# A change to a kernel

A Trainium2 kernel in Tile for eight cores. Each change is traced through the code before it is run; then its result is given, and at the end why.

## The inputs

From the reference program:

~~~python
kernel_name = 'mk_prb_d1_jaxref_r4_c28868'
~~~

The reference program's inputs, by name, type and shape, before any split over the cores:

~~~text
L0_attn_x: bfloat16 [4, 512, 512]
L0_attn_Wq: bfloat16 [512, 512]
L0_attn_bq: bfloat16 [512]
L0_attn_Wk: bfloat16 [512, 512]
L0_attn_bk: bfloat16 [512]
L0_attn_Wv: bfloat16 [512, 512]
L0_attn_bv: bfloat16 [512]
L0_attn_Wo: bfloat16 [512, 512]
L0_attn_bo: bfloat16 [512]
L0_ffn_gate_cp: bfloat16 [8134]
L0_ffn_up_cp: bfloat16 [8134]
L0_ffn_down_cp: bfloat16 [8134]
~~~

## The kernel

This version passes the check below.

~~~python
import numpy as np
import ml_dtypes
import concourse.bass as bass
from concourse import mybir
from concourse.libnrt import ArmIdentity, get_dma_mask_from_physical
BF = mybir.dt.bfloat16
F32 = mybir.dt.float32
I32 = mybir.dt.int32
AF = mybir.ActivationFunctionType
OP = mybir.AluOpType
ET = mybir.EngineType
AX = mybir.AxisListType
NCTRL = 8134
NB, BQ, NTAP = 52, 20, 6
KR = BQ * NTAP
XW = 1024
PADL = 16
SAFE = 60.0
QS = float(1.0 / np.sqrt(32.0))
GROUPS = [list(range(8))]
UNITS = {4: (0, 0, 4), 5: (0, 4, 8), 6: (1, 0, 4), 7: (1, 4, 6), 8: (1, 6, 8)}
NARM = 128
KOFF = [0, 512, 896, 1152]
def input_shard_spec():
    return {
        "L0_attn_x": (("core_b", "hbm"), None, None),
        "L0_attn_Wq": (None, "core_a"),
        "L0_attn_Wk": (None, "core_a"),
        "L0_attn_Wv": (None, "core_a"),
        "L0_attn_Wo": ("core_a", None),
        "L0_attn_bq": ("core_a",),
        "L0_attn_bk": ("core_a",),
        "L0_attn_bv": ("core_a",),
    }
def _xq(ql):
    return (ql // 140) * 139 + ql % 140
def _spline_tables():
    n = 2048 * 512
    t = np.linspace(0.0, NCTRL - 1.0, n, dtype=np.float64)
    i = np.clip(np.floor(t).astype(np.int64), 0, NCTRL - 2)
    f = (t - i).astype(np.float32).astype(np.float64)
    f2, f3 = f * f, f * f * f
    co = np.stack([0.5 * (-f + 2 * f2 - f3), 0.5 * (2 - 5 * f2 + 3 * f3),
                   0.5 * (f + 4 * f2 - 3 * f3), 0.5 * (-f2 + f3)])
    idx = np.stack([np.clip(i + k, 0, NCTRL - 1) for k in (-1, 0, 1, 2)])
    nt = np.zeros((8, BQ, NTAP, NB, 128), np.float64)
    base = []
    ql = np.arange(1024)
    x = _xq(ql)
    pp = np.arange(128)
    for c in range(8):
        s = (1024 * c + ql)[:, None] * 128 + pp[None, :]
        ix = idx[:, s] - x[None, :, None]
        lo = int(ix.min())
        assert ix.max() - lo < NTAP, (c, lo, ix.max())
        base.append(lo)
        for k in range(4):
            np.add.at(nt, (c, (ql % BQ)[:, None], ix[k] - lo, (ql // BQ)[:, None], pp[None, :]), co[k][s])
    assert min(base) + PADL >= 0
    assert max(base) + NTAP + XW <= NCTRL + PADL
    return nt.reshape(8, KR, NB * 128).astype(ml_dtypes.bfloat16), base
SLOPE = 2.0 ** (-0.5 * (np.arange(16) + 1))
def _attn_tables():
    out = np.zeros((8, 128, 40), np.float32)
    for c in range(8):
        half = c // 4
        for g in range(2):
            for qt in range(4):
                for h in range(4):
                    out[c, :, g * 16 + qt * 4 + h] = SLOPE[half * 8 + g * 4 + h] * (384 - 128 * qt)
        out[c, :, 32] = 1.0 / 16 if half else 1.0
        for h in range(4):
            out[c, 32 * h, 36 + h] = 1.0
    return out
def _bf(a):
    return np.asarray(a, np.float32).astype(ml_dtypes.bfloat16)
def _shift_tables():
    out = np.zeros((8, 128, 2, 512), ml_dtypes.bfloat16)
    q = np.arange(512)
    for c in range(8):
        for g in range(2):
            for h in range(4):
                sl = SLOPE[c // 4 * 8 + g * 4 + h]
                hi = _bf(sl)
                lo = _bf(sl - np.float32(hi))
                o = out[c, 32 * h:32 * h + 32, g]
                o[0] = _bf(-sl * (q - 511.0))
                for r in range(1, 16):
                    o[r] = _bf((q % 128) // 8 == r - 1)
                o[16] = o[18] = hi
                o[17] = o[19] = lo
    return out
def _aug_tables():
    out = np.zeros((32, 4, 2, 128), np.float32)
    k = np.arange(128)
    out[0] = 1.0
    for r in range(1, 16):
        out[r, :, 0, :] = np.where(k >= 8 * r, -30000.0, 0.0)
    for kt in range(4):
        out[16:18, kt] = 128.0 * kt - 512.0
        out[18:20, kt] = k + 1.0
    return np.tile(_bf(out), (4, 1, 1, 1))
def _const_tables():
    out = np.zeros((128, 128 + BQ * 2 + 128 + 32), np.float32)
    out[:, 0:128] = np.eye(128)
    for r in range(KR):
        out[r, 128 + r // NTAP] = 1.0
        out[r, 128 + BQ + r // NTAP] = 0.5
    out[:, 168:296] = 1.0
    a = np.arange(128)
    out[:, 296:328] = a[:, None] // 32 == np.arange(32)[None, :] % 4
    return _bf(out)
def kernel(tc, ins, outs):
    nc = tc.nc
    x_d = ins["L0_attn_x"]
    wq_d, wk_d, wv_d, wo_d = (ins["L0_attn_W" + s] for s in "qkvo")
    bq_d, bk_d, bv_d, bo_d = (ins["L0_attn_b" + s] for s in "qkvo")
    cps = [ins["L0_ffn_%s_cp" % s] for s in ("gate", "up", "down")]
    out_d = outs[0].rearrange("b s d -> (b s) d")
    nt_np, base = _spline_tables()
    NTD = nc.inline_tensor(nt_np, name="spline_nt")
    ATD = nc.inline_tensor(_attn_tables(), name="attn_tab")
    STD = nc.inline_tensor(_shift_tables(), name="shift_tab")
    GTD = nc.inline_tensor(_aug_tables(), name="aug_tab")
    CTD = nc.inline_tensor(_const_tables(), name="const_tab")
    for c in range(8):
        assert (c * 65066 + 883) // 64 == base[c] + PADL
    sb = tc.sbuf_pool(name="sb", bufs=1)
    psF = tc.psum_pool(name="psF", bufs=2)
    psC = tc.psum_pool(name="psC", bufs=2)
    dr = tc.tile_pool(name="dr", bufs=1, space=bass.MemoryType.DRAM)
    wk = tc.sbuf_pool(name="wkp", bufs=3)
    with sb as sb, psF as psF, psC as psC, dr as dr, wk as wkp, tc.manual_schedule():
        phase = {}
        def open_banks(bufs):
            if phase:
                phase["cm"].__exit__(None, None, None)
            phase["cm"] = tc.psum_pool(name="psA%d" % len(phase), bufs=bufs)
            phase["pool"] = phase["cm"].__enter__()
            phase[len(phase)] = None
        def bank1(name):
            return phase["pool"].tile([128, 512], F32, name=name, tag="A")
        def bank4(name):
            return phase["pool"].tile([128, 4, 512], F32, name=name, tag="A")
        def bankF(name):
            return psF.tile([128, 512], F32, name=name, tag="F")
        def bankC(name):
            return psC.tile([128, 512], F32, name=name, tag="C")
        cpad = dr.tile([2 * PADL + 3 * NCTRL], BF, name="cpad")
        def cpd(w):
            return dict(out=cpad[PADL + w * NCTRL:PADL + (w + 1) * NCTRL].rearrange("(a b) -> a b", a=14), in_=cps[w][:].rearrange("(a b) -> a b", a=14))
        warm = sb.tile([128, 512], BF, name="warm")
        nc.vector.memset(warm[:], 0.0)
        x_sb = sb.tile([128, 4, 512], BF, name="x_sb")
        xr = x_d[0].rearrange("(t p) f -> p t f", p=128)
        wsb = {}
        for nm_, d in (("q", wq_d), ("k", wk_d), ("v", wv_d)):
            wsb[nm_] = sb.tile([128, 4, 256], BF, name="w" + nm_)
        actw = sb.tile([128, 2], F32, name="actw")
        eps = sb.tile([128, 1], F32, name="eps")
        nc.vector.memset(eps[:], 1e-5)
        for t in range(4):
            (nc.scalar if t % 2 else nc.sync).dma_start(out=x_sb[:, t, :], in_=xr[:, t, :])
        nc.scalar.activation(actw[:, 0:1], warm[:, 0:1], AF.Sqrt)
        for w in range(3):
            nc.gpsimd.dma_start(**cpd(w))
        ends, pads = cpad[0:PADL], cps[0][0:PADL]
        nc.scalar.dma_start(out=bass.AP(tensor=ends.tensor, offset=ends.offset, ap=[[PADL + 3 * NCTRL, 2], [1, PADL]]),
                            in_=bass.AP(tensor=pads.tensor, offset=pads.offset, ap=[[0, 2], [1, PADL]]))
        ct = sb.tile([128, 328], BF, name="ct")
        nc.sync.dma_start(out=ct[:], in_=CTD[:])
        ident, rmask, rmaskh, ones = ct[:, 0:128], ct[0:KR, 128:148], ct[0:KR, 148:168], ct[:, 168:296]
        hsel = ct[:, 296:328]
        pid = nc.sync.partition_id()
        bqk = sb.tile([128, 4], BF, name="bqk")
        nc.scalar.dma_start(out=wsb["q"][:], in_=wq_d[:].rearrange("(c p) n -> p c n", p=128))
        cpx = sb.tile([KR, 3, XW], BF, name="cpx")
        off = nc.sync.snap((pid * 65066 + 883) // 64)
        nt = sb.tile([KR, NB, 128], BF, name="nt")
        def ntload(a, b):
            nc.sync.dma_start(out=nt[:, a:b, :].rearrange("p a b -> p (a b)"),
                              in_=NTD[bass.ds(pid, 1), :, a * 128:b * 128].rearrange("a p f -> (a p) f"))
        nc.sync.dma_start(out=wsb["k"][:], in_=wk_d[:].rearrange("(c p) n -> p c n", p=128))
        ntload(0, 16)
        nc.sync.dma_start(out=bqk[:, 0:2], in_=bq_d[:].rearrange("(g p) -> p g", p=128))
        nc.sync.dma_start(out=bqk[:, 2:4], in_=bk_d[:].rearrange("(g p) -> p g", p=128))
        srcw = cpad[bass.ds(off, 2 * NCTRL + XW)]
        for w in range(3):
            nc.sync.dma_start(out=cpx[:, w, :], in_=bass.AP(tensor=srcw.tensor, offset=srcw.offset + w * NCTRL, ap=[[0, BQ], [1, NTAP], [1, XW]]))
        ntload(16, 32)
        nc.sync.dma_start(out=wsb["v"][:], in_=wv_d[:].rearrange("(c p) n -> p c n", p=128))
        ntload(32, 52)
        at = sb.tile([128, 40], F32, name="at")
        nc.sync.dma_start(out=at[:], in_=ATD[bass.ds(pid, 1), :, :].rearrange("a p f -> (a p) f"))
        nm = sb.tile([128, 2, 512], BF, name="nm")
        nc.sync.dma_start(out=nm[:], in_=STD[bass.ds(pid, 1), :, :, :].rearrange("a p g f -> (a p) g f"))
        aug = sb.tile([128, 4, 2, 128], BF, name="aug")
        nc.sync.dma_start(out=aug[:], in_=GTD[:])
        bvb = sb.tile([128, 256], BF, name="bvb")
        nc.sync.dma_start(out=bvb[:], in_=bv_d[:].unsqueeze(0).to_broadcast([128, 256]))
        bob = sb.tile([128, 512], BF, name="bob")
        nc.sync.dma_start(out=bob[:], in_=bo_d[:].unsqueeze(0).to_broadcast([128, 512]))
        wo = sb.tile([128, 2, 512], BF, name="wo")
        nc.sync.dma_start(out=wo[:], in_=wo_d[:].rearrange("(g p) n -> p g n", p=128))
        pidv = nc.vector.partition_id()
        halfv = pidv // 4
        def warmup(n):
            wp = bankC("wp")
            for _ in range(n):
                nc.tensor.matmul(wp[:], lhsT=warm[:, 0:128], rhs=warm[:], start=True, stop=True)
        gu = [sb.tile([128, 2, 2, 4, 128], BF, name="gu%d" % i) for i in range(1, 4)]
        dw = sb.tile([128, 8, 512], BF, name="dw")
        rb = [sb.tile([128, 512], BF, name="rb%d" % i) for i in range(2)]
        ob = [[sb.tile([128, k, 256], BF, name="ob%d%d" % (i, k)) for k in (3, 4)] for i in range(4)]
        warmup(8)
        arms = {a.logical: a for a in (ArmIdentity(k, n=NARM) for k in range(NARM))}
        def mask(a, b):
            return get_dma_mask_from_physical(a.pa.phys, b.pa.phys)
        def bits(m):
            return bin(m).count("1")
        def send(arm, peer, dst, src, sem):
            cc.remote_dma(dst, src, remote_sem=sem, pid=peer.pa.pnc, routing_id=peer.pa.rid, dma_engine_mask=mask(arm, peer))
        bqf = sb.tile([128, 4], F32, name="bqf")
        st = sb.tile([128, 4, 6], F32, name="st")
        mv = sb.tile([128, 4, 2], F32, name="mv")
        ve = sb.tile([128, 4], F32, name="ve")
        rs = sb.tile([128, 4], F32, name="rs")
        xn = sb.tile([128, 4, 512], BF, name="xn")
        xnT = sb.tile([128, 4, 512], BF, name="xnT")
        def stats(t):
            nc.vector.bn_stats(st[:, t, :], x_sb[:, t, :])
        def aggr(t):
            nc.vector.bn_aggr(mv[:, t, :], st[:, t, :])
        def rstd(t):
            nc.scalar.activation(ve[:, t:t + 1], mv[:, t, 1:2], AF.Sqrt, bias=eps[:])
        def recs(t):
            nc.vector.reciprocal(rs[:, t:t + 1], ve[:, t:t + 1])
        def norm(t):
            nc.vector.tensor_scalar(xn[:, t, :], x_sb[:, t, :], mv[:, t, 0:1], rs[:, t:t + 1], op0=OP.subtract, op1=OP.mult)
        stats(0)
        aggr(0)
        rstd(0)
        stats(1)
        recs(0)
        norm(0)
        aggr(1)
        rstd(1)
        stats(2)
        recs(1)
        norm(1)
        aggr(2)
        rstd(2)
        stats(3)
        recs(2)
        norm(2)
        aggr(3)
        rstd(3)
        nc.vector.tensor_scalar(bqf[:, 0:2], bqk[:, 0:2], QS, None, op0=OP.mult)
        nc.vector.tensor_copy(bqf[:, 2:4], bqk[:, 2:4])
        recs(3)
        norm(3)
        def xpose(t):
            tp = psF.tile([128, 4, 128], BF, name="tp", tag="F")
            for c in range(4):
                nc.tensor.transpose(tp[:, c, :], xn[:, t, c * 128:(c + 1) * 128], ident)
            nc.scalar.copy(xnT[:, :, t * 128:(t + 1) * 128], tp[:])
        cc_cm = tc.collective(replica_groups=GROUPS, shared_outs=[t[:] for t in gu + [dw] + rb] + [o[:] for p in ob for o in p], sems=14)
        cc = cc_cm.__enter__()
        wt = sb.tile([128, 512], F32, name="wt")
        nc.gpsimd.iota(wt[:], pattern=[[1, 512]], base=-511, channel_multiplier=0, allow_small_or_imprecise_dtypes=True)
        nc.gpsimd.affine_select(wt[:, 384:512], wt[:, 384:512], pattern=[[-1, 128]], compare_op=OP.is_ge, fill=-3e7, base=0, channel_multiplier=1)
        qT = sb.tile([128, 2, 512], BF, name="qT")
        kT = sb.tile([128, 2, 512], BF, name="kT")
        v = sb.tile([128, 4, 256], BF, name="v")
        R = sb.tile([KR, NB, 3, BQ], BF, name="R")
        wgu = sb.tile([128, 2, 2, 4, 128], BF, name="wgu")
        wd8 = sb.tile([128, 2, 4, 512], BF, name="wd8")
        M = sb.tile([128, 2, 4, 4], F32, name="M")
        Mt = sb.tile([128, 4, 4, 32], BF, name="Mt")
        P = [sb.tile([128, 4, 1280], BF, name="P%d" % g) for g in range(2)]
        ctx = sb.tile([128, 2, 2, 2, 128], BF, name="ctx")
        pq = []
        def qq(t):
            if t == 0:
                pq.extend(bankC("pq") for _ in range(2))
            for g in range(2):
                for c in range(4):
                    nc.tensor.matmul(pq[g][:, t * 128:(t + 1) * 128], lhsT=wsb["q"][:, c, g * 128:(g + 1) * 128], rhs=xnT[:, c, t * 128:(t + 1) * 128],
                                     start=c == 0, stop=c == 3)
            if t == 3:
                for g in range(2):
                    nc.scalar.activation(qT[:, g, :], pq[g][:], AF.Identity, bias=bqf[:, g:g + 1], scale=QS)
        def kk(g):
            pk = bankF("pk")
            for c in range(4):
                nc.tensor.matmul(pk[:], lhsT=wsb["k"][:, c, g * 128:(g + 1) * 128], rhs=xnT[:, c, :], start=c == 0, stop=c == 3)
            nc.scalar.activation(kT[:, g, :], pk[:], AF.Identity, bias=bqf[:, 2 + g:3 + g])
        pvs = {}
        def vv(t):
            t2, tt = t // 2, t % 2
            if tt == 0:
                pvs[t2] = psC.tile([128, 2, 256], F32, name="pv", tag="C")
            for c in range(4):
                nc.tensor.matmul(pvs[t2][:, tt, :], lhsT=xnT[:, c, t * 128:(t + 1) * 128], rhs=wsb["v"][:, c, :], start=c == 0, stop=c == 3)
        def vev(t2):
            nc.vector.tensor_tensor(v[:, t2 * 2:t2 * 2 + 2, :], pvs[t2][:], bvb[:].unsqueeze(1).to_broadcast([128, 2, 256]), op=OP.add)
        def masks(w):
            m = rmaskh if w == 2 else rmask
            i0 = cpx[:, w, 0:973]
            i0 = bass.AP(tensor=i0.tensor, offset=i0.offset, ap=[list(i0.ap[0]), [139, 7], [20, 7], [1, 20]])
            nc.vector.tensor_tensor(R[:, 0:49, w, :].rearrange("p (g b) q -> p g b q", g=7), i0,
                                    m.unsqueeze(1).unsqueeze(1).to_broadcast([KR, 7, 7, BQ]), op=OP.mult)
            nc.vector.tensor_tensor(R[:, 49:51, w, :], cpx[:, w, 973:1013].rearrange("p (b q) -> p b q", b=2),
                                    m.unsqueeze(1).to_broadcast([KR, 2, BQ]), op=OP.mult)
            nc.vector.tensor_tensor(R[:, 51, w, 0:4], cpx[:, w, 1013:1017], m[:, 0:4], op=OP.mult)
        spl = {}
        def spline(bk):
            ps = spl[bk] = (bankF if bk == 4 else bank1)("ps")[:, 0:480].rearrange("p (w q) -> p w q", w=3)
            nq = 160 if bk < 6 else 64
            for b8 in range(8):
                b = bk * 8 + b8
                if b >= NB:
                    break
                m = min(BQ, nq - b8 * BQ)
                nc.tensor.matmul(ps[:, :, b8 * BQ:b8 * BQ + m], lhsT=nt[:, b, :], rhs=R[:, b, :, 0:m], start=True, stop=True)
        def splineg(bk, act):
            nq = 160 if bk < 6 else 64
            o0, no = bk * 40, nq // 4
            lo = o0
            while lo < o0 + no:
                hi = min(o0 + no, (lo // 128 + 1) * 128)
                dst, src = wgu[:, lo // 128, :, :, lo % 128:lo % 128 + hi - lo], spl[bk][:, 0:2, (lo - o0) * 4:(hi - o0) * 4].rearrange("p w (o c) -> p w c o", c=4)
                (nc.scalar.copy if act else nc.vector.tensor_copy)(dst, src)
                lo = hi
        def splined(bk):
            nq = 160 if bk < 6 else 64
            dst = wd8[:, :, 0, :].rearrange("p h (i o) -> p h i o", i=8)[:, :, :, bk * 10:bk * 10 + nq // 16]
            src = spl[bk][:, 2, 0:nq].rearrange("p (o h i) -> p h i o", h=2, i=8)
            nc.scalar.copy(dst, src)
        def smax(g, qt):
            kw = (qt + 1) * 128
            s2 = bank4("s2")
            for h in range(4):
                r = slice(32 * h, 32 * h + 32)
                nc.tensor.matmul(s2[:, h, 0:kw], lhsT=qT[r, g, qt * 128:qt * 128 + 128], rhs=kT[r, g, 0:kw], start=True, stop=True)
            for h in range(4):
                full = wkp.tile([128, 512], F32, name="full")
                nc.vector.scalar_tensor_tensor(full[:, 0:kw], wt[:, 512 - kw:512], float(SLOPE[g * 4 + h]), s2[:, h, 0:kw], op0=OP.mult, op1=OP.add)
                nc.vector.reduce_max(M[:, g, qt, h:h + 1], full[:, 0:kw], axis=AX.X)
        def nmx(g):
            nc.vector.memset(Mt[:], 0.0)
            nc.vector.tensor_tensor(Mt[:, :, :, 0], at[:, g * 16:g * 16 + 16].rearrange("p (a b) -> p a b", a=4), M[:, g], op=OP.subtract)
            tp = phase["pool"].tile([128, 4, 1024], BF, name="tpm", tag="A")[:, :, 0:128]
            for qt in range(4):
                nc.tensor.transpose(tp[:, qt, :], Mt[:, qt].rearrange("p a b -> p (a b)"), ident)
            for h in range(4):
                r = slice(32 * h, 32 * h + 1)
                nc.vector.tensor_copy(nm[r, g, :].rearrange("p (a b) -> p a b", a=4), tp[r])
        def sexp(g, kt):
            n = 512 - kt * 128
            s1 = bank4("s1")
            for h in range(4):
                r = slice(32 * h, 32 * h + 32)
                nc.tensor.matmul(s1[:, h, 0:n], lhsT=kT[r, g, kt * 128:kt * 128 + 128], rhs=qT[r, g, kt * 128:512], start=True, stop=False)
            for h in range(4):
                r = slice(32 * h, 32 * h + 32)
                nc.tensor.matmul(s1[:, h, 0:128], lhsT=aug[r, kt, 0, :], rhs=nm[r, g, kt * 128:kt * 128 + 128], start=False, stop=kt == 3)
            if kt < 3:
                for h in range(4):
                    r = slice(32 * h, 32 * h + 32)
                    nc.tensor.matmul(s1[:, h, 128:n], lhsT=aug[r, kt, 1, :], rhs=nm[r, g, kt * 128 + 128:512], start=False, stop=True)
            nc.scalar.activation(P[g][:, :, KOFF[kt]:KOFF[kt] + n], s1[:, :, 0:n], AF.Exp)
            dg = P[g][:, :, KOFF[kt]:KOFF[kt] + 128]
            nc.gpsimd.affine_select(dg, dg, pattern=[[0, 4], [1, 128]], compare_op=OP.is_ge, fill=0.0, base=0, channel_multiplier=-1)
        pcl = {}
        def av(g, kt):
            n = 512 - kt * 128
            if kt == 0:
                pcl[g] = (bankC("pc"), bankC("pl"))
            pc, pl = pcl[g]
            for h in range(4):
                r = slice(32 * h, 32 * h + 32)
                nc.tensor.matmul(pc[r, kt * 128:512], lhsT=v[:, kt, (g * 4 + h) * 32:(g * 4 + h) * 32 + 32], rhs=P[g][:, h, KOFF[kt]:KOFF[kt] + n],
                                 start=kt == 0, stop=kt == 3)
            for h in range(4):
                r = slice(32 * h, 32 * h + 32)
                nc.tensor.matmul(pl[r, kt * 128:512], lhsT=ones[:, 0:32], rhs=P[g][:, h, KOFF[kt]:KOFF[kt] + n], start=kt == 0, stop=kt == 3)
        rds = {}
        def recip(g):
            dt_ = sb.tile([128, 16, 32], F32, name="dt%d" % g)
            nc.vector.transpose(dt_[:].rearrange("p a b -> p (a b)"), pcl[g][1][:])
            rds[g] = dt_
        def recip2(g):
            dt_ = rds[g]
            rf = sb.tile([128, 16], F32, name="rf%d" % g)
            rds[g] = sb.tile([128, 512], F32, name="rd%d" % g)
            nc.vector.reciprocal(rf[:], dt_[:, :, 0])
            nc.vector.tensor_copy(dt_[:], rf[:].unsqueeze(2).to_broadcast([128, 16, 32]))
            nc.vector.transpose(rds[g][:], dt_[:].rearrange("p a b -> p (a b)"))
        def ctxo(g, half):
            po = halfv if half else 1 - halfv
            c = slice(half * 256, half * 256 + 256)
            nc.vector.tensor_tensor(ctx[:, g, :, bass.ds(po, 1), :].rearrange("p s a t -> p s (a t)"), pcl[g][0][:, c].rearrange("p (s t) -> p s t", s=2),
                                    rds[g][:, c].rearrange("p (s t) -> p s t", s=2), op=OP.mult)
        sq = sb.tile([128, 2, 2, 512], BF, name="sq")
        def square(eng, w, g):
            eng.tensor_tensor(sq[:, w, g, :], (qT, kT)[w][:, g, :], (qT, kT)[w][:, g, :], op=OP.mult)
        def norms():
            pn = bankF("pn")
            for i in range(4):
                w, g = i // 2, i % 2
                nc.tensor.matmul(pn[32 * i:32 * i + 32, :], lhsT=hsel, rhs=sq[:, w, g, :], start=True, stop=True)
            return pn
        def nmax(pn):
            mx = sb.tile([128, 1], BF, name="mx")
            nc.vector.reduce_max(mx[:], pn[:], axis=AX.X)
            return mx
        fq = {}
        def flag(pn, mx):
            nc.tensor.matmul(pn[0:1, 0:128], lhsT=mx[:], rhs=ident, start=True, stop=True)
            fq["row"] = sb.tile([1, 128], F32, name="row")
            nc.vector.tensor_copy(fq["row"][:], pn[0:1, 0:128])
        def flag2():
            bnd = sb.tile([1, 1], F32, name="bnd")
            jk = sb.tile([1, 64], F32, name="jk")
            row = fq["row"]
            nc.vector.tensor_tensor_reduce(out=jk[:], in0=row[:, 0:64], in1=row[:, 64:128], scale=1.0, scalar=0.0, op0=OP.mult, op1=OP.max, accum_out=bnd[:])
            fl = sb.tile([1, 1], I32, name="fl")
            nc.vector.tensor_scalar(fl[:], bnd[:], SAFE * SAFE, None, op0=OP.is_gt)
            return fl
        def true_max(fl):
            unsafe = nc.values_load(fl[0:1, 0:1], engines=(ET.PE, ET.DVE))
            with tc.If(unsafe == 1, preferred_fallthrough_block=False):
                for g in range(2):
                    for qt in range(4):
                        smax(g, qt)
                    nmx(g)
        def sendgu():
            for arm in tc.SwitchCoreId([ET.Pool], n=NARM):
                for i in range(1, 4):
                    peer = arms[arm.logical ^ i]
                    send(arm, peer, gu[i - 1][:], wgu[:], cc.sems[i - 1])
                for i in range(1, 4):
                    cc.wait_inc(cc.sems[i - 1], bits(mask(arms[arm.logical ^ i], arm)), acquire=[gu[i - 1][:]])
        v8 = wd8[:].rearrange("p h d (u v f) -> p h d u v f", u=2, v=2)
        def spread(d):
            if d == 1:
                for e in range(2):
                    nc.gpsimd.tensor_copy(v8[:, :, 1, :, e], v8[:, :, 0, :, 1 - e])
            else:
                for e in range(2):
                    nc.gpsimd.tensor_copy(v8[:, :, d, e], v8[:, :, d - 2, 1 - e])
        def senddw():
            inc = cc.remote_dma_broadcast_einops(dw[:], wd8[:].rearrange("p a b f -> p (a b) f"), remote_sem=cc.sems[3], rearrange="R p S f -> S p R f")
            cc.wait_inc(cc.sems[3], inc, acquire=[dw[:]])
        it_sb = sb.tile([128, 2, 8, 2, 128], BF, name="it_sb")
        xo = sb.tile([128, 4, 2, 2, 128], BF, name="xo")
        xb = sb.tile([128, 2, 512], F32, name="xb")
        its = {}
        def ffn(i, w):
            if i < 4:
                ks, rhs, dst = range(2 * i, 2 * i + 2), xo[:, :, 0].rearrange("p c a b -> p c (a b)"), it_sb[:, 0, 2 * i:2 * i + 2].rearrange("p k a b -> p k (a b)")
            else:
                po, a, b = UNITS[i]
                ks, rhs, dst = range(a, b), xo[:, :, 1, po], it_sb[:, 1, a:b, po]
            n = 256 if i < 4 else 128
            pt = psC.tile([128, len(ks), n], F32, name="pgu", tag="C") if i >= 7 and w == 1 else psF.tile([128, len(ks), n], F32, name="pgu", tag="F")
            for j, k in enumerate(ks):
                for c in range(4):
                    nc.tensor.matmul(pt[:, j, :], lhsT=(gu[k // 2 - 1] if k > 1 else wgu)[:, k % 2, w, c, :],
                                     rhs=rhs[:, c], start=c == 0, stop=c == 3)
            if w == 0:
                th = wkp.tile([128, len(ks), n], F32, name="th")
                nc.scalar.activation(th[:], pt[:], AF.Tanh, scale=0.5)
                sg = wkp.tile([128, len(ks), n], BF, name="sg")
                nc.vector.scalar_tensor_tensor(sg[:], th[:], 1.0, pt[:], op0=OP.add, op1=OP.mult)
                its[i] = sg
            else:
                nc.vector.tensor_tensor(dst, its[i][:], pt[:], op=OP.mult)
        part = sb.tile([128, 2, 512], BF, name="part")
        mine = [sb.tile([128, 512], BF, name="mine%d" % i) for i in range(2)]
        accs = {}
        def oproj(st_, po, lo=0, hi=512, start=False, stop=False):
            if start:
                accs[st_, po, lo] = bank1("acc")[:, 0:hi - lo]
            for g in range(2):
                nc.tensor.matmul(accs[st_, po, lo], lhsT=ctx[:, g, st_, po, :], rhs=wo[:, g, lo:hi], start=start and g == 0, stop=stop and g == 1)
        def down(st_, po, lo=0, hi=512, ks=range(8), start=False, stop=False):
            if start:
                accs[st_, po, lo] = bank1("acc")[:, 0:hi - lo]
            for k in ks:
                nc.tensor.matmul(accs[st_, po, lo], lhsT=it_sb[:, st_, k, po, :], rhs=dw[:, lo // 64:hi // 64, k * 64:(k + 1) * 64],
                                 start=start and k == ks[0], stop=stop and k == ks[-1])
        def pcopy(st_):
            nc.scalar.copy(part[:, st_, :], accs[st_, 0, 0])
        def addpart(st_):
            nc.vector.tensor_tensor(xb[:, st_, :], xb[:, st_, :], rb[st_][:], op=OP.add)
        def final(st_, lo, hi):
            nc.vector.tensor_tensor(mine[st_][:, lo:hi], accs[st_, 1, lo], xb[:, st_, lo:hi], op=OP.add)
        def exchange(parts, halves=()):
            for arm in tc.SwitchCoreId([ET.Pool], n=NARM):
                r = arm.logical % 8
                root, peer = arms[arm.logical - r], arms[arm.logical ^ 4]
                for n, s_, lo, hi in parts if r else ():
                    far = r // 4
                    send(arm, root, ob[n][far][:, r - (4 if far else 1), :], mine[s_][:, lo:hi], cc.sems[6 + 2 * n + far])
                for s_ in halves:
                    send(arm, peer, rb[s_][:], part[:, s_, :], cc.sems[4 + s_])
                for s_ in halves:
                    cc.wait_inc(cc.sems[4 + s_], bits(mask(peer, arm)), acquire=[rb[s_][:]])
                if r == 0:
                    for n, s_, lo, hi in parts:
                        for far, ks in ((0, range(1, 4)), (1, range(4, 8))):
                            cc.wait_inc(cc.sems[6 + 2 * n + far], sum(bits(mask(arms[arm.logical + k], root)) for k in ks), acquire=[ob[n][far][:]])
        def store(parts):
            with tc.If(pid == 0):
                for n, st_, lo, hi in parts:
                    dst = out_d.rearrange("(r t p) f -> p r t f", r=8, t=2)[:, :, st_, lo:hi]
                    nc.sync.dma_start(out=dst[:, 0], in_=mine[st_][:, lo:hi])
                for n, st_, lo, hi in parts:
                    dst = out_d.rearrange("(r t p) f -> p r t f", r=8, t=2)[:, :, st_, lo:hi]
                    nc.sync.dma_start(out=dst[:, 2:8:2], in_=ob[n][0][:])
                    nc.sync.dma_start(out=dst[:, 1:8:2], in_=ob[n][1][:])
        def xos(half):
            po = halfv if half else 1 - halfv
            nc.vector.tensor_copy(xo[:, :, :, bass.ds(po, 1), :].rearrange("p c s a t -> p c s (a t)"), xnT[:, :, half * 256:half * 256 + 256].rearrange("p c (s t) -> p c s t", s=2))
        def xbias():
            nc.vector.tensor_tensor(xb[:], x_sb[:, bass.ds(halfv * 2, 2), :], bob[:].unsqueeze(1).to_broadcast([128, 2, 512]), op=OP.add)
        open_banks(4)
        xpose(0)
        xpose(1)
        qq(0)
        xos(0)
        qq(1)
        xpose(2)
        xpose(3)
        qq(2)
        qq(3)
        for w in range(3):
            masks(w)
        kk(0)
        square(nc.gpsimd, 0, 1)
        nc.gpsimd.tensor_scalar(wt[:], wt[:], at[:, 32:33], None, op0=OP.mult)
        kk(1)
        square(nc.vector, 0, 0)
        xos(1)
        square(nc.vector, 1, 0)
        for bk in range(4):
            spline(bk)
        square(nc.vector, 1, 1)
        pn = norms()
        splineg(0, True)
        splined(0)
        splineg(1, False)
        splineg(2, True)
        splined(1)
        vv(0)
        mx = nmax(pn)
        nc.scalar.activation(actw[:, 1:2], warm[:, 0:1], AF.Exp)
        vv(1)
        flag(pn, mx)
        splineg(3, False)
        fl = flag2()
        vv(2)
        vv(3)
        for bk in (4, 5, 6):
            spline(bk)
        splineg(4, True)
        splined(2)
        splineg(5, True)
        splineg(6, True)
        sendgu()
        for bk in range(3, 7):
            splined(bk)
        open_banks(1)
        true_max(fl)
        vev(0)
        vev(1)
        spread(1)
        spread(2)
        sexp(0, 0)
        spread(3)
        ffn(0, 0)
        ffn(0, 1)
        sexp(0, 1)
        av(0, 0)
        ffn(1, 0)
        sexp(0, 2)
        av(0, 1)
        ffn(1, 1)
        sexp(0, 3)
        senddw()
        av(0, 2)
        ffn(4, 0)
        sexp(1, 0)
        av(0, 3)
        recip(0)
        ffn(4, 1)
        recip2(0)
        ffn(6, 0)
        ctxo(0, 0)
        ctxo(0, 1)
        sexp(1, 1)
        ffn(6, 1)
        ffn(2, 0)
        sexp(1, 2)
        av(1, 0)
        ffn(2, 1)
        sexp(1, 3)
        av(1, 1)
        ffn(3, 0)
        av(1, 2)
        av(1, 3)
        recip(1)
        ffn(3, 1)
        ffn(5, 0)
        ffn(5, 1)
        recip2(1)
        ctxo(1, 0)
        ctxo(1, 1)
        xbias()
        open_banks(4)
        down(0, 0, start=True)
        down(1, 0, start=True)
        oproj(0, 0, stop=True)
        pcopy(0)
        oproj(1, 0, stop=True)
        pcopy(1)
        exchange([], (0, 1))
        addpart(0)
        for lo, hi in ((0, 256), (256, 512)):
            oproj(0, 1, lo, hi, start=True)
            down(0, 1, lo, hi, stop=True)
            final(0, lo, hi)
        early = [(0, 0, 0, 256), (1, 0, 256, 512)]
        exchange(early)
        store(early)
        addpart(1)
        ffn(7, 0)
        ffn(7, 1)
        ffn(8, 0)
        ffn(8, 1)
        oproj(1, 1, 0, 256, start=True)
        down(1, 1, 0, 256, range(8), stop=True)
        oproj(1, 1, 256, 512, start=True)
        down(1, 1, 256, 512, range(8), stop=True)
        final(1, 0, 256)
        final(1, 256, 512)
        last = [(2, 1, 0, 256), (3, 1, 256, 512)]
        exchange(last)
        store(last)
        phase["cm"].__exit__(None, None, None)
        cc_cm.__exit__(None, None, None)
~~~

## The check

Each version is built for the chip and then run in the instruction-level simulator with its race detector on. The run must end, and the outputs must be finite and agree with the reference within bounds. A version can fail by a data race, a semaphore race, a deadlock, NaN or inf, wrong values, a read of memory that it has not written, or a refusal by the build. The simulator fills memory that was never written with NaN and refuses most reads of bytes that still belong to an earlier tile. Tile gives a tile its slot at its first write; tiles of one tag take their slots in the order in which the code first writes them, while other ready work may be reordered; a deadlock over slots is found when the kernel is built.

## Change 1, to the kernel above

~~~diff
--- before.py
+++ after.py
@@ -173,31 +173,31 @@
         hsel = ct[:, 296:328]
         pid = nc.sync.partition_id()
         bqk = sb.tile([128, 4], BF, name="bqk")
-        nc.scalar.dma_start(out=wsb["q"][:], in_=wq_d[:].rearrange("(c p) n -> p c n", p=128))
+        nc.gpsimd.dma_start(out=wsb["q"][:], in_=wq_d[:].rearrange("(c p) n -> p c n", p=128))
         cpx = sb.tile([KR, 3, XW], BF, name="cpx")
         off = nc.sync.snap((pid * 65066 + 883) // 64)
         nt = sb.tile([KR, NB, 128], BF, name="nt")
         def ntload(a, b):
             nc.sync.dma_start(out=nt[:, a:b, :].rearrange("p a b -> p (a b)"),
                               in_=NTD[bass.ds(pid, 1), :, a * 128:b * 128].rearrange("a p f -> (a p) f"))
+        bvb = sb.tile([128, 256], BF, name="bvb")
         nc.sync.dma_start(out=wsb["k"][:], in_=wk_d[:].rearrange("(c p) n -> p c n", p=128))
-        ntload(0, 16)
         nc.sync.dma_start(out=bqk[:, 0:2], in_=bq_d[:].rearrange("(g p) -> p g", p=128))
         nc.sync.dma_start(out=bqk[:, 2:4], in_=bk_d[:].rearrange("(g p) -> p g", p=128))
         srcw = cpad[bass.ds(off, 2 * NCTRL + XW)]
         for w in range(3):
             nc.sync.dma_start(out=cpx[:, w, :], in_=bass.AP(tensor=srcw.tensor, offset=srcw.offset + w * NCTRL, ap=[[0, BQ], [1, NTAP], [1, XW]]))
-        ntload(16, 32)
         nc.sync.dma_start(out=wsb["v"][:], in_=wv_d[:].rearrange("(c p) n -> p c n", p=128))
-        ntload(32, 52)
+        ntload(0, 24)
+        nc.sync.dma_start(out=bvb[:], in_=bv_d[:].unsqueeze(0).to_broadcast([128, 256]))
+        ntload(24, 40)
+        ntload(40, 52)
         at = sb.tile([128, 40], F32, name="at")
         nc.sync.dma_start(out=at[:], in_=ATD[bass.ds(pid, 1), :, :].rearrange("a p f -> (a p) f"))
         nm = sb.tile([128, 2, 512], BF, name="nm")
         nc.sync.dma_start(out=nm[:], in_=STD[bass.ds(pid, 1), :, :, :].rearrange("a p g f -> (a p) g f"))
         aug = sb.tile([128, 4, 2, 128], BF, name="aug")
         nc.sync.dma_start(out=aug[:], in_=GTD[:])
-        bvb = sb.tile([128, 256], BF, name="bvb")
-        nc.sync.dma_start(out=bvb[:], in_=bv_d[:].unsqueeze(0).to_broadcast([128, 256]))
         bob = sb.tile([128, 512], BF, name="bob")
         nc.sync.dma_start(out=bob[:], in_=bo_d[:].unsqueeze(0).to_broadcast([128, 512]))
         wo = sb.tile([128, 2, 512], BF, name="wo")
@@ -237,28 +237,6 @@
             nc.vector.reciprocal(rs[:, t:t + 1], ve[:, t:t + 1])
         def norm(t):
             nc.vector.tensor_scalar(xn[:, t, :], x_sb[:, t, :], mv[:, t, 0:1], rs[:, t:t + 1], op0=OP.subtract, op1=OP.mult)
-        stats(0)
-        aggr(0)
-        rstd(0)
-        stats(1)
-        recs(0)
-        norm(0)
-        aggr(1)
-        rstd(1)
-        stats(2)
-        recs(1)
-        norm(1)
-        aggr(2)
-        rstd(2)
-        stats(3)
-        recs(2)
-        norm(2)
-        aggr(3)
-        rstd(3)
-        nc.vector.tensor_scalar(bqf[:, 0:2], bqk[:, 0:2], QS, None, op0=OP.mult)
-        nc.vector.tensor_copy(bqf[:, 2:4], bqk[:, 2:4])
-        recs(3)
-        norm(3)
         def xpose(t):
             tp = psF.tile([128, 4, 128], BF, name="tp", tag="F")
             for c in range(4):
@@ -290,20 +268,26 @@
             if t == 3:
                 for g in range(2):
                     nc.scalar.activation(qT[:, g, :], pq[g][:], AF.Identity, bias=bqf[:, g:g + 1], scale=QS)
-        def kk(g):
-            pk = bankF("pk")
-            for c in range(4):
-                nc.tensor.matmul(pk[:], lhsT=wsb["k"][:, c, g * 128:(g + 1) * 128], rhs=xnT[:, c, :], start=c == 0, stop=c == 3)
-            nc.scalar.activation(kT[:, g, :], pk[:], AF.Identity, bias=bqf[:, 2 + g:3 + g])
+        pk = []
+        def kk(t):
+            if t == 0:
+                pk.extend(bank1("pk") for _ in range(2))
+            for g in range(2):
+                for c in range(4):
+                    nc.tensor.matmul(pk[g][:, t * 128:(t + 1) * 128], lhsT=wsb["k"][:, c, g * 128:(g + 1) * 128], rhs=xnT[:, c, t * 128:(t + 1) * 128],
+                                     start=c == 0, stop=c == 3)
+            if t == 3:
+                nc.scalar.activation(kT[:, 0, :], pk[0][:], AF.Identity, bias=bqf[:, 2:3])
+                nc.vector.tensor_scalar(kT[:, 1, :], pk[1][:], bqf[:, 3:4], None, op0=OP.add)
         pvs = {}
         def vv(t):
             t2, tt = t // 2, t % 2
             if tt == 0:
-                pvs[t2] = psC.tile([128, 2, 256], F32, name="pv", tag="C")
+                pvs[t2] = bank1("pv")[:].rearrange("p (a b) -> p a b", a=2)
             for c in range(4):
                 nc.tensor.matmul(pvs[t2][:, tt, :], lhsT=xnT[:, c, t * 128:(t + 1) * 128], rhs=wsb["v"][:, c, :], start=c == 0, stop=c == 3)
         def vev(t2):
-            nc.vector.tensor_tensor(v[:, t2 * 2:t2 * 2 + 2, :], pvs[t2][:], bvb[:].unsqueeze(1).to_broadcast([128, 2, 256]), op=OP.add)
+            nc.vector.tensor_tensor(v[:, t2 * 2:t2 * 2 + 2, :], pvs[t2], bvb[:].unsqueeze(1).to_broadcast([128, 2, 256]), op=OP.add)
         def masks(w):
             m = rmaskh if w == 2 else rmask
             i0 = cpx[:, w, 0:973]
@@ -315,7 +299,7 @@
             nc.vector.tensor_tensor(R[:, 51, w, 0:4], cpx[:, w, 1013:1017], m[:, 0:4], op=OP.mult)
         spl = {}
         def spline(bk):
-            ps = spl[bk] = (bankF if bk == 4 else bank1)("ps")[:, 0:480].rearrange("p (w q) -> p w q", w=3)
+            ps = spl[bk] = bank1("ps")[:, 0:480].rearrange("p (w q) -> p w q", w=3)
             nq = 160 if bk < 6 else 64
             for b8 in range(8):
                 b = bk * 8 + b8
@@ -332,11 +316,11 @@
                 dst, src = wgu[:, lo // 128, :, :, lo % 128:lo % 128 + hi - lo], spl[bk][:, 0:2, (lo - o0) * 4:(hi - o0) * 4].rearrange("p w (o c) -> p w c o", c=4)
                 (nc.scalar.copy if act else nc.vector.tensor_copy)(dst, src)
                 lo = hi
-        def splined(bk):
+        def splined(bk, act):
             nq = 160 if bk < 6 else 64
             dst = wd8[:, :, 0, :].rearrange("p h (i o) -> p h i o", i=8)[:, :, :, bk * 10:bk * 10 + nq // 16]
             src = spl[bk][:, 2, 0:nq].rearrange("p (o h i) -> p h i o", h=2, i=8)
-            nc.scalar.copy(dst, src)
+            (nc.scalar.copy if act else nc.vector.tensor_copy)(dst, src)
         def smax(g, qt):
             kw = (qt + 1) * 128
             s2 = bank4("s2")
@@ -406,7 +390,7 @@
         def square(eng, w, g):
             eng.tensor_tensor(sq[:, w, g, :], (qT, kT)[w][:, g, :], (qT, kT)[w][:, g, :], op=OP.mult)
         def norms():
-            pn = bankF("pn")
+            pn = bankC("pn")
             for i in range(4):
                 w, g = i // 2, i % 2
                 nc.tensor.matmul(pn[32 * i:32 * i + 32, :], lhsT=hsel, rhs=sq[:, w, g, :], start=True, stop=True)
@@ -457,18 +441,27 @@
         xo = sb.tile([128, 4, 2, 2, 128], BF, name="xo")
         xb = sb.tile([128, 2, 512], F32, name="xb")
         its = {}
-        def ffn(i, w):
+        def ffn(i, w, post=True):
             if i < 4:
-                ks, rhs, dst = range(2 * i, 2 * i + 2), xo[:, :, 0].rearrange("p c a b -> p c (a b)"), it_sb[:, 0, 2 * i:2 * i + 2].rearrange("p k a b -> p k (a b)")
+                ks, rhs = range(2 * i, 2 * i + 2), xo[:, :, 0].rearrange("p c a b -> p c (a b)")
             else:
                 po, a, b = UNITS[i]
-                ks, rhs, dst = range(a, b), xo[:, :, 1, po], it_sb[:, 1, a:b, po]
+                ks, rhs = range(a, b), xo[:, :, 1, po]
             n = 256 if i < 4 else 128
             pt = psC.tile([128, len(ks), n], F32, name="pgu", tag="C") if i >= 7 and w == 1 else psF.tile([128, len(ks), n], F32, name="pgu", tag="F")
             for j, k in enumerate(ks):
                 for c in range(4):
                     nc.tensor.matmul(pt[:, j, :], lhsT=(gu[k // 2 - 1] if k > 1 else wgu)[:, k % 2, w, c, :],
                                      rhs=rhs[:, c], start=c == 0, stop=c == 3)
+            if post:
+                ffnpost(i, w, pt)
+            return pt
+        def ffnpost(i, w, pt):
+            if i < 4:
+                ks, dst, n = range(2 * i, 2 * i + 2), it_sb[:, 0, 2 * i:2 * i + 2].rearrange("p k a b -> p k (a b)"), 256
+            else:
+                po, a, b = UNITS[i]
+                ks, dst, n = range(a, b), it_sb[:, 1, a:b, po], 128
             if w == 0:
                 th = wkp.tile([128, len(ks), n], F32, name="th")
                 nc.scalar.activation(th[:], pt[:], AF.Tanh, scale=0.5)
@@ -527,61 +520,88 @@
         def xbias():
             nc.vector.tensor_tensor(xb[:], x_sb[:, bass.ds(halfv * 2, 2), :], bob[:].unsqueeze(1).to_broadcast([128, 2, 512]), op=OP.add)
         open_banks(4)
+        stats(0)
+        aggr(0)
+        rstd(0)
+        stats(1)
+        aggr(1)
+        rstd(1)
+        recs(0)
+        norm(0)
         xpose(0)
+        stats(2)
+        aggr(2)
+        recs(1)
+        norm(1)
+        rstd(2)
         xpose(1)
+        stats(3)
+        aggr(3)
+        recs(2)
+        norm(2)
+        rstd(3)
         qq(0)
+        qq(1)
+        recs(3)
+        norm(3)
+        xpose(2)
+        nc.vector.tensor_scalar(bqf[:, 0:2], bqk[:, 0:2], QS, None, op0=OP.mult)
+        nc.vector.tensor_copy(bqf[:, 2:4], bqk[:, 2:4])
+        kk(0)
+        xpose(3)
+        kk(1)
         xos(0)
-        qq(1)
-        xpose(2)
-        xpose(3)
+        for w in range(3):
+            masks(w)
         qq(2)
         qq(3)
-        for w in range(3):
-            masks(w)
-        kk(0)
         square(nc.gpsimd, 0, 1)
         nc.gpsimd.tensor_scalar(wt[:], wt[:], at[:, 32:33], None, op0=OP.mult)
-        kk(1)
+        xos(1)
         square(nc.vector, 0, 0)
-        xos(1)
+        kk(2)
+        kk(3)
         square(nc.vector, 1, 0)
-        for bk in range(4):
+        square(nc.vector, 1, 1)
+        nc.scalar.activation(actw[:, 1:2], warm[:, 0:1], AF.Exp)
+        for t in range(4):
+            vv(t)
+        vev(0)
+        pn = norms()
+        mx = nmax(pn)
+        vev(1)
+        for bk in range(3):
             spline(bk)
-        square(nc.vector, 1, 1)
-        pn = norms()
+        flag(pn, mx)
+        fl = flag2()
         splineg(0, True)
-        splined(0)
+        splined(0, True)
         splineg(1, False)
+        splined(1, False)
         splineg(2, True)
-        splined(1)
-        vv(0)
-        mx = nmax(pn)
-        nc.scalar.activation(actw[:, 1:2], warm[:, 0:1], AF.Exp)
-        vv(1)
-        flag(pn, mx)
+        splined(2, True)
+        for bk in (3, 4):
+            spline(bk)
         splineg(3, False)
-        fl = flag2()
-        vv(2)
-        vv(3)
-        for bk in (4, 5, 6):
+        splined(3, False)
+        splineg(4, True)
+        for bk in (5, 6):
             spline(bk)
-        splineg(4, True)
-        splined(2)
-        splineg(5, True)
+        splineg(5, False)
         splineg(6, True)
         sendgu()
-        for bk in range(3, 7):
-            splined(bk)
+        splined(5, False)
+        splined(4, True)
+        splined(6, True)
+        p0 = [ffn(0, w, post=False) for w in range(2)]
         open_banks(1)
         true_max(fl)
-        vev(0)
-        vev(1)
         spread(1)
         spread(2)
+        for w in range(2):
+            ffnpost(0, w, p0[w])
         sexp(0, 0)
         spread(3)
-        ffn(0, 0)
-        ffn(0, 1)
         sexp(0, 1)
         av(0, 0)
         ffn(1, 0)
@@ -613,19 +633,17 @@
         av(1, 3)
         recip(1)
         ffn(3, 1)
+        recip2(1)
         ffn(5, 0)
-        ffn(5, 1)
-        recip2(1)
         ctxo(1, 0)
         ctxo(1, 1)
+        ffn(5, 1)
         xbias()
         open_banks(4)
-        down(0, 0, start=True)
-        down(1, 0, start=True)
-        oproj(0, 0, stop=True)
-        pcopy(0)
-        oproj(1, 0, stop=True)
-        pcopy(1)
+        for st_ in range(2):
+            down(st_, 0, start=True)
+            oproj(st_, 0, stop=True)
+            pcopy(st_)
         exchange([], (0, 1))
         addpart(0)
         for lo, hi in ((0, 256), (256, 512)):
~~~

### Trace

1. Hunks in order.
 - Loads: `wsb["q"]` moves to the Pool queue. `nt` splits at 24 and 40 instead of 16 and 32. `bvb` is declared and loaded earlier.
 - The layernorm calls leave their old place and return, reordered, after `open_banks(4)`.
 - `kk(t)` now works per 128 tokens into two `bank1` tiles (tag A). The g=1 evacuation goes to Vector.
 - `pv` moves from tag C to tag A. `spline(4)` moves from F to A. `pn` moves from F to C.
 - `splined` gains `act`. `ffn` is split into matmuls and `ffnpost`.
 - The schedule is reordered: `vev` comes before the bank switch, and unit 0's matmuls before `open_banks(1)`.
 - Tail: `recip2(1)` and `ctxo` are shifted, and `down/oproj/pcopy` run per `st_`.

2. Loads. Do the `nt` pieces cover every block? They are 0..24, 24..40 and 40..52, so all 52 of NB are covered. `bvb` keeps its shape and is loaded before `vev(0)` in code order. `wq` on Pool is a plain copy; the other two weights go into BF tiles of the same form through `nc.sync`, so the source needs no cast. The Trainium skill allows plain copies on the software path. It counts 128 partitions with 4 runs each, 512 descriptors over 16 engines, about 32 per engine, a small load. Nothing that Pool issues earlier waits on `wq`.

3. Layernorm order. DVE: stats0, aggr0, stats1, aggr1, recs0, norm0, stats2, aggr2, recs1, norm1, stats3, aggr3, recs2, norm2, recs3, norm3. ACT: rstd0, rstd1, copy of xpose0, rstd2, copy of xpose1, rstd3, then the copies of xpose2 and xpose3.
 Can ACT and DVE block each other? recs2 needs rstd2, which sits behind the xpose0 copy. That copy needs norm0, which is earlier on DVE. recs3 needs rstd3, behind the xpose1 copy, which needs norm1, also earlier. No cycle forms. Every `xn[:, t]` is written before its transpose, and `ve`, `rs` and `mv` columns are written before use.

4. Projections. `qq(0)` and `qq(1)` read `xnT` columns 0..255, from xpose0 and xpose1. `kk(0)`, `kk(1)` read the same columns. `qq(2)`, `qq(3)`, `kk(2)`, `kk(3)` come after xpose3. `xos(0)` reads 0..255 and `xos(1)` reads 256..511, both after their writers.
 Does `start=c == 0` at t=1 damage the t=0 result in the same bank? The Trainium skill's PSUM page says the first-matmul flag clears written-bits over the bank, not data. Each (g, t) group of four matmuls finishes before the next group begins in that bank, and no later matmul touches columns 0..127. At t=3 columns 384..511 overwrite and the three finished ranges keep their sums.
 The evacuations read `pk[0]` on ACT and `pk[1]` on DVE: two tiles, two banks. `bqf[:, 3:4]` is an fp32 per-partition scalar, written by `tensor_copy(bqf[:, 2:4], ...)` before `kk(0)`. DVE has one PSUM tensor input and a BF output in SBUF, which is legal.

5. Tag A with four slots, first writes in order: pk0, pk1, pv0, pv1, ps0, ps1, ps2, ps3, ps4, ps5, ps6.
 - ps0 needs pk0: freed by the ACT evacuation in `kk(3)`.
 - ps1 needs pk1: freed by the DVE evacuation.
 - ps2 needs pv0: `vev(0)` is written before `spline(0)`.
 - ps3 needs pv1: `vev(1)` also precedes.
 - ps4 needs ps0: `splineg(0, True)`, `splined(0, True)` precede `spline(3)`.
 - ps5 needs ps1 and ps6 needs ps2: both pairs of readers precede.
 Every release lies earlier in the written order, so no slot cycle arises. Banks: A 4, F 2, C 2, total 8.

6. Tag C: wp, pq0, pq1, pn, then pc and pl of g=0. pn takes a slot once a pq is evacuated by `qq(3)`, long before `norms()`. pc and pl need pq1 and pn. Is pn still held when `av(0, 0)` runs? Its last reader is the row copy in `flag`, before `open_banks(1)`. That question ends there.
 Tag F: tp0..tp3, then the two p0 tiles. The tps are released by ACT copies. `ffn(1, 0)` is the next F tile, and `ffnpost(0, 0)` and `ffnpost(0, 1)` are written before it. The first gate's `pt` is read by Tanh and by `scalar_tensor_tensor` inside that post call, the second by the multiply.

7. Does `true_max` disturb p0? Inside the If only `phase["pool"]` tiles are allocated, from psA, plus `wkp` tag `full`. F is untouched, so p0 lives across the block safely. All psA tiles of the first phase (pk, pv, ps) have their readers before `open_banks(1)`: splined 5, 4 and 6 come just before it, and `vev` earlier.

8. Splines. Are all pieces produced? `splineg` covers 0..6; `splined` covers 0, 1, 2, 3, 5, 4, 6. Engines per bank: 0 ACT/ACT, 1 DVE/DVE, 2 ACT/ACT, 3 DVE/DVE, 4 ACT/ACT, 5 DVE/DVE, 6 ACT/ACT, so no bank has two readers on different engines at once. The DVE copy has partition plus three free dims, the same rank as the `splineg` copies already on DVE. All `wgu` writes precede `sendgu()`, and all d=0 `wd8` writes precede `spread` and `senddw`. `wgu` is only read by the p0 matmuls while it is sent.

9. Flag path. `square(vector, 1, 1)` reads `kT[:, 1]` after its DVE write, with a dependency that Tile sees. The four squares precede `norms()`. `nmax` reads pn before `flag` overwrites `pn[0:1, 0:128]`. `fl` is ready before `values_load`.

10. Unit split. For i<4 `ffnpost` rebuilds the same `ks`, `dst` and n=256; for others `it_sb[:, 1, a:b, po]` and n=128. `its[i]` is set at w=0 and used at w=1. `xo` for unit 0 is filled by both `xos` calls, and k=0,1 read `wgu`, which is local, so no remote wait is skipped.

11. Tail. `recip2(1)` follows `recip(1)`; `ctxo` follows it; both `ctxo` and `ffn(5, 1)` precede `down(1, 0)`. Each po=0 accumulation is alone in its bank: 8 down matmuls open it, 2 oproj close it, then the copy to `part`. acc slots: two taken, then 0,1 halves take two more; later ones reuse evacuated slots. The exchange itself is unchanged.

12. Weighing. No fault was followed to a failure. The riskiest new access is the tag-A rotation holding pk and pv ahead of seven ps tiles; `vev(0)` and `vev(1)` before `for bk in range(3)` close it, with the engine-consistent `splined` readers behind. What remains is unseen builder behaviour around p0 living across the If. The forecast is a pass.

Verdict before the run: it passes the check (chance of passing: 87 in 100).

### Result

The version passed the check.

## Why change 1 passed

A near version deadlocked:

~~~text
concourse.bass_interp.DeadlockException: Deadlock detected!
Core 0, ins I-1250, BassTilePoolBoundary (release boundary of pool psA0) from kernel.py::137 deadlocked waiting for instruction I-1417, InstTensorCopy from kernel.py::323 to complete in instruction I-1250
Core 0, ins I-1251, BassTilePoolBoundary (alloc boundary of pool psA3) from kernel.py::139 deadlocked waiting for instruction I-1250, BassTilePoolBoundary (release boundary of pool psA0) from kernel.py::137 to complete in instruction I-1251
[cut]
~~~

From that version to this one:

~~~diff
--- before.py
+++ after.py
@@ -591,4 +591,5 @@
         splineg(6, True)
         sendgu()
+        splined(5, False)
         splined(4, True)
         splined(6, True)
@@ -596,5 +597,4 @@
         open_banks(1)
         true_max(fl)
-        splined(5, False)
         spread(1)
         spread(2)
~~~

The place most easily broken is the hand-over of the four tag-A banks at `open_banks(1)`. Its `phase["cm"].__exit__(None, None, None)` releases the first pool, psA0, before psA3 is opened, so a reader of a psA0 tile must not be written behind a user of psA3 on its engine. In this version `splined(5, False)`, the last read of `spl[5]`, stands right after `sendgu()`, followed by `splined(4, True)` and `splined(6, True)`. The `ps` of `spline(5)` comes from `bank1`, hence from psA0.

The near version had `splined(5, False)` after `true_max(fl)`. Its message says that I-1250, the release boundary of psA0, waits for I-1417, an InstTensorCopy, and that I-1251, the alloc boundary of psA3, waits for I-1250. I-1417 is that Vector copy: the message gives its kind and its line, kernel.py::323, which by the hunk header `@@ -332,11 +316,11 @@` is the copy line of `splined`, and in the near version `splined(5, False)` is the only call of it written after the boundary. The printed part does not show what holds I-1417. Likely it sits on Vector's queue behind the If that it was written after, which closes the cycle. The rule comes from the code and the message: under `tc.manual_schedule()` a pool's release waits for its tiles' readers and the next pool on its banks waits for the release, so a reader written after a user of the next pool on its engine waits behind the thing that waits for it.

On a chip. No chip run of this version is shown, and a pass in the simulator leaves that open.

The trace in hindsight. The forecast was right. Step 7 decided it: all readers of pk, pv and ps precede `open_banks(1)`, and it names "splined 5, 4 and 6". Step 12 ranked the slot rotation of step 5 as the main risk, while the near version's fault lies at the pool boundary. One false detail, in step 8: "`wgu` is only read by the p0 matmuls while it is sent". Units 4 and 6 have `ks` 0 to 3, so `ffn(4, ...)` and `ffn(6, ...)` also read `wgu` for k 0 and 1, and no printed line puts the send's end before them. These are reads too, so the conclusion stands. The pass settles step 12's doubt about p0 living across the If, in the simulator.

To carry over. When a manually scheduled kernel closes one PSUM pool to open another, and a change moves evacuations near that point, list every reader of the old pool's tiles and check that each is written before the close.
